# A change to a kernel

A Trainium2 kernel in raw Bass. Each change is traced through the code before it is run; then its result is given, and at the end why.

## The inputs

The reference program's inputs, by name, type and shape:

~~~text
x: float32 [32, 128, 128]
ctx_512: float32 [32, 128, 64]
g_xattn: float32 [1]
g_ffn: float32 [1]
L0_xattn_Wq: float32 [128, 1024]
L0_xattn_Wk: float32 [64, 1024]
L0_xattn_Wv: float32 [64, 1024]
L0_xattn_Wo: float32 [1024, 128]
L0_xattn_bo: float32 [128]
L0_ffn_gate_w: float32 [32, 128]
L0_ffn_gate_bias: float32 [32]
L0_ffn_expert_gate: float32 [32, 64, 128]
L0_ffn_expert_up: float32 [32, 64, 128]
L0_ffn_expert_down: float32 [32, 128, 64]
L0_ffn_shared_gate: float32 [128, 128]
L0_ffn_shared_up: float32 [128, 128]
L0_ffn_shared_down: float32 [128, 128]
~~~

## The kernel

This version passes the check below. Parts that the changes do not touch are left out, as marked.

~~~python
from contextlib import ExitStack
import concourse.bass as bass
from concourse import mybir
F32 = mybir.dt.float32
F32R = mybir.dt.float32r
BF16 = mybir.dt.bfloat16
I32 = mybir.dt.int32
ACT = mybir.ActivationFunctionType
ALU = mybir.AluOpType
AX_X = mybir.AxisListType.X
P = 128
NB = 32
D = 128
HEADS, HD, CD = 16, 64, 64
PAIRS = HEADS // 2
CB = 4
NCH = NB // CB
CT = CB * P
NE, EI = 32, 64
# ... lines 20 to 36 left out
ROUTE_FROM, ROUTE_PLACES = 2 * 3 + 1, 21
HIDS = 5
UPS = 3
WBC_SLOTS = 4
WBC_GROUPS = (UNITS - 1) // 2
WEIGHTS_AT = 14
# ... lines 43 to 50 stand in the diff
            return stack.enter_context(nc.sbuf_tensor(name, shape, dt))
        def sem(name):
            return stack.enter_context(nc.semaphore(name))
# ... lines 54 to 57 left out
        x_sb = sb("x_sb", [P, NB, D])
        ident = sb("ident", [P, P])
# ... lines 60 to 63 left out
        bo_bc = sb("bo_bc", [P, D])
        bo_gated = sb("bo_gated", [P, D])
        area = sb("area", [P, 6, 1024])
# ... lines 67 to 73 stand in the diff
        result, y_t = tokens[:, 2 + HIDS, :], tokens[:, 3 + HIDS, :]
# ... lines 75 to 81 stand in the diff
        bn6 = sb("bn6", [P, 2, CB, 6])
        mean_var = sb("mean_var", [P, 2, CB, 2])
# ... lines 84 to 90 left out
        mean2 = sb("mean2", [P, NB])
        rstd2 = sb("rstd2", [P, NB])
        xn = sb("xn", [P, CB, D])
        xnt_hi = sb("xnt_hi", [P, CT], F32R)
        xnt_lo = sb("xnt_lo", [P, CT], F32R)
        halves = sb("halves", [P, 2, 2 * PAIRS * 2 * P], F32R)
        g_hi, g_lo = (halves[:, i, :].rearrange("p (r h n) -> p r h n", r=2, h=PAIRS) for i in range(2))
        hid_hi, hid_lo = (halves[:, i, 0:SLOTS * CT].rearrange("p (s n) -> p s n", s=SLOTS) for i in range(2))
# ... lines 99 to 105 stand in the diff
        router_w = sb("router_w", [P, NE])
        bias_bc = sb("bias_bc", [P, NE])
        x2t = sb("x2t", [P, CT])
        x2t_hi = sb("x2t_hi", [P, 2, CT], F32R)
        x2t_lo = sb("x2t_lo", [P, 2, CT], F32R)
# ... lines 111 to 119 left out
        weight = sb("weight", [P, CB, NE])
        weight_inv = sb("weight_inv", [P, CB])
# ... lines 122 to 127 stand in the diff
        gate_ps, up_ps, route_ps, y_ps, misc_ps = bank[0:2], bank[2:5], bank[5], bank[6], bank[7]
        x_in = [sem("x_in0"), sem("x_in1")]
        wqk_in, wvo_in, small_in, router_in = sem("wqk_in"), sem("wvo_in"), sem("small_in"), sem("router_in")
        keys_in = [sem(f"keys_in{b}") for b in range(CB)]
        raw_in = [sem(f"raw_in{b}") for b in range(CB)]
        wraw_in = [sem("wraw_in0"), sem("wraw_in1")]
        maxrow_in = [sem("maxrow_in0"), sem("maxrow_in1")]
        result_free = sem("result_free")
        zeroed, const_step, const_ready = sem("zeroed"), sem("const_step"), sem("const_ready")
        neg_zeroed, neg_ready = sem("neg_zeroed"), sem("neg_ready")
        tanh_ready, bo_ready = sem("tanh_ready"), sem("bo_ready")
        fold_done, ahi_ready, alo_ready, c_ready = (
            sem("fold_done"), sem("ahi_ready"), sem("alo_ready"), sem("c_ready"))
        ln_step, xn_ready = [sem("ln_step"), sem("ln2_step")], sem("xn_ready")
        xt_done, xhi_ready, xlo_ready = sem("xt_done"), sem("xhi_ready"), sem("xlo_ready")
        g_done, ghi_ready, glo_ready = sem("g_done"), sem("ghi_ready"), sem("glo_ready")
        ctxhi_ready, ctx_ready = sem("ctxhi_ready"), sem("ctx_ready")
        warm_ready = sem("warm_ready")
        waits_passed, loads_begun = sem("waits_passed"), sem("loads_begun")
        wsplit_hi, wsplit_ready = sem("wsplit_hi"), sem("wsplit_ready")
# ... lines 148 to 155 stand in the diff
        route_step, weight_ready = sem("route_step"), sem("weight_ready")
        wt_done, wt_ready, rows_out = sem("wt_done"), sem("wt_ready"), sem("rows_out")
        wbc_in = [sem(f"wbc_in{slot}") for slot in range(WBC_SLOTS)]
        gate_done, up_done = sem("gate_done"), sem("up_done")
        silu_ready, gated_ready = sem("silu_ready"), sem("gated_ready")
        hid_ready, hidhi_ready, hidlo_ready = sem("hid_ready"), sem("hidhi_ready"), sem("hidlo_ready")
        down_done, yt_ready = sem("down_done"), sem("yt_ready")
        y_done, result_ready = sem("y_done"), sem("result_ready")
        last_lo_ready, halves_out = sem("last_lo_ready"), [sem("half_out0"), sem("half_out1")]
        def wait(eng, s, value):
            if isinstance(value, int) and value <= 0:
                return
            eng.wait_ge(s, value)
        x_dram = x.rearrange("b n d -> n b d")
        out_dram = out.rearrange("b n d -> n b d")
        def pairs_of(h):
            return slice(4 * h, 4 * h + 4)
        def rows(q):
            return slice(q * HD, q * HD + HD)
# ... lines 175 to 193 left out
        def _(sp):
            def wait_first(s, value):
# ... lines 196 to 203 stand in the diff
                        .then_inc(raw_in[b], 16)
            def load_weights(slot, cols):
                sp.dma_start(w_raw[:, slot, :], experts[:, bass.ds(cols, WSTEP)]).then_inc(wraw_in[slot], 16)
            def load_max_row(t, parity, before):
                wait_first(maxt_ready, t + 1)
                wait_first(st_done, 4 * before + 4)
# ... lines 210 to 215 stand in the diff
            sp.dma_start(x_sb[:, 0:CB, :], x_dram[:, 0:CB, :]).then_inc(x_in[0], 16)
            sp.dma_start(wq_pair, wq_t.rearrange("(p r) n -> r p n", r=P)).then_inc(wqk_in, 16)
            sp.wait_ge(zeroed, 2)
# ... lines 219 to 223 left out
            sp.dma_start(wo_pair, wo.rearrange("(p r) n -> r p n", r=P)).then_inc(wvo_in, 16)
# ... lines 225 to 228 left out
            sp.dma_start(bo_bc[:], bo.rearrange("(a n) -> a n", a=1).broadcast_to([P, D])).then_inc(small_in, 16)
# ... lines 230 to 235 left out
            sp.dma_start(router_w[:], router_t).then_inc(router_in, 16)
            sp.dma_start(x_sb[:, CB:NB, :], x_dram[:, CB:NB, :]).then_inc(x_in[1], 16)
            for slot in range(2):
                load_weights(slot, slot * WSTEP)
            sp.wait_ge(const_ready, 1)
            load_max_row(0, 0, -2)
            def attention(c, first, last):
                for b in range(CB):
# ... lines 244 to 250 left out
                    if not (last and b == CB - 1):
                        load_max_row(t + 1, (b + 1) % 2, t - 1)
# ... lines 253 to 258 stand in the diff
                sp.dma_start(rows_dram[bass.ds(c, 1), :, :].rearrange("a e n -> (a e) n"), weight_rows[:])\
                    .then_inc(rows_out, 16)
            def load_group(c, g):
                if g == 0:
                    wait_first(rows_out, 16 * c + 16)
                if g >= WBC_SLOTS:
                    wait_first(hid_ready, UNITS * c + 2 * (g - WBC_SLOTS) + 3)
                elif not isinstance(c, int) or c > 0:
                    wait_first(hid_ready, UNITS * (c - 1) + 2 * (g + WBC_GROUPS - WBC_SLOTS) + 3)
                for i in range(2):
                    picked = rows_dram[bass.ds(c, 1), 4 * g + i:4 * g + i + 3:2, :].broadcast_to([EI, 2, CT])
                    sp.dma_start(wbc[i * EI:(i + 1) * EI, g % WBC_SLOTS, :, :], picked)\
                        .then_inc(wbc_in[g % WBC_SLOTS], 16)
            def store_result(c):
                wait_first(result_ready, c + 1)
                sp.dma_start(out_dram[:, bass.ds(c * CB, CB), :], result.rearrange("p (b d) -> p b d", b=CB))\
                    .then_inc(result_free, 16)
            def experts_of(c, first, last):
                for g in range(WBC_SLOTS, WBC_GROUPS):
                    if g == WBC_GROUPS - 1 and not first:
                        store_result(c - 1)
                    load_group(c, g)
                if not last:
                    store_rows(c + 1)
# ... lines 283 to 290 stand in the diff
            for i in range(2):
                wait_first(result_ready, NCH + i)
                b = CB * (NCH - 1) + i * CB // 2
                sp.dma_start(out_dram[:, b:b + CB // 2, :],
                             result[:, halved(i)].rearrange("p (b d) -> p b d", b=CB // 2)).then_inc(halves_out[i], 16)
            sp.wait_ge(result_free, 16 * NCH)
            for i in range(2):
                sp.wait_ge(halves_out[i], 16)
        @block.gpsimd
        def _(pool):
            nc.gpsimd.memset(wk_diag, 0.0).then_inc(zeroed, 1)
            nc.gpsimd.memset(wv_diag, 0.0).then_inc(zeroed, 1)
            nc.gpsimd.memset(ones_col[:], 1.0).then_inc(const_step, 1)
# ... lines 304 to 309 stand in the diff
            nc.gpsimd.affine_select(out=ident[:], in_=ident[:], compare_op=ALU.not_equal, fill=1.0, base=0,
                                    pattern=[[-1, P]], channel_multiplier=1).then_inc(const_ready, 1)
            def split_context(b, t, c):
                pool.wait_ge(raw_in[b], 32 * c + 32)
                wait(pool, bias_added, t - CB + 1)
                wait(pool, st_done, 4 * (t - CB) + 4)
                nc.gpsimd.tensor_tensor(ctx_hi[:, b, :], ctx_raw[:, b, :], ones_col[:].broadcast_to([P, P]), ALU.mult)\
# ... lines 317 to 320 left out
            def split_weights(slot, t, nth, contexts):
# ... lines 322 to 324 left out
                nc.gpsimd.tensor_tensor(w_hi[:, cols], w_raw[:, slot, :], ones_col[:].broadcast_to([P, WSTEP]),
                                        ALU.mult).then_inc(wsplit_hi, 1)
# ... lines 327 to 329 left out
            def add_bias(t, c):
                pool.wait_ge(xn_ready, CB * (c + 1))
                tile = x_sb[:, bass.ds(t, 1), :].rearrange("p a d -> p (a d)")
                nc.gpsimd.tensor_tensor(tile, tile, bo_gated[:], ALU.add).then_inc(bias_added, 1)
# ... lines 334 to 343 stand in the diff
                        split_context(b, t + CB, c + 1)
            pool.wait_ge(bo_ready, 1)
            pool.wait_ge(x_in[1], 16)
            in_chunks(pool, attention)
            def x2t_low(c, parity):
                pool.wait_ge(x2hi_ready, c + 1)
                nc.gpsimd.tensor_tensor(x2t_lo[:, parity, :], x2t[:], raw(x2t_hi[:, parity, :]), ALU.subtract)\
                    .then_inc(x2lo_ready, 1)
            def experts_low(c, parity, first, last):
                for u in range(UNITS - 1 if last else UNITS):
                    n = UNITS * c + u
                    pool.wait_ge(hidhi_ready, n + 1)
                    wait(pool, down_done, free_of(SLOTS, c, u))
                    nc.gpsimd.tensor_tensor(hid_lo[:, u % SLOTS, :], hid[:, u % HIDS, :], raw(hid_hi[:, u % SLOTS, :]),
# ... lines 358 to 364 stand in the diff
            def xt_high(i):
                act.wait_ge(xt_done, i + 1)
                wait(act, g_done, 8 * i)
                nc.scalar.activation(xnt_hi[:], ut_ps[:], ACT.Copy).then_inc(xhi_ready, 1)
            def g_high(g, ring, banks=range(4)):
                for j in banks:
                    act.wait_ge(g_done, 4 * g + j + 1)
                    wait(act, st_done, 8 * g - 8)
                    nc.scalar.activation(g_hi[:, ring, 2 * j:2 * j + 2, :],
                                         bank[j][:].rearrange("p (h n) -> p h n", h=2), ACT.Copy)\
                        .then_inc(ghi_ready, 1)
            def max_out(t, parity, loads_before):
# ... lines 377 to 387 stand in the diff
                nc.scalar.activation(x2t[:], ps[:], ACT.Copy).then_inc(x2t_ready, 1)
            def x2t_high(c, parity):
                act.wait_ge(x2t_ready, c + 1)
                wait(act, up_done, UNITS * (c - 1))
                nc.scalar.activation(x2t_hi[:, parity, :], x2t[:], ACT.Copy).then_inc(x2hi_ready, 1)
# ... lines 393 to 407 left out
            nc.scalar.activation(bo_gated[:], bo_bc[:], ACT.Copy, scale=tanh_g[:, 0:1]).then_inc(bo_ready, 1)
            g_high(0, 0)
            for i in range(2):
                act.wait_ge(fold_done, i + 3)
                nc.scalar.activation(c_pair[:, 4 * i:4 * i + 4, :], u_ps[i][:].rearrange("p (h n) -> p h n", h=4),
                                     ACT.Copy, scale=tanh_g[:, 0:1]).then_inc(c_ready, 1)
# ... lines 414 to 416 left out
            def exp_of(t, h, q):
                k = 2 * h + q
                act.wait_ge(st_done, 4 * t + k + 1)
                wait(act, u_done, 4 * t + k - 3)
                nc.scalar.activation(probs_t[:, k, :, :], st_ps[q][:].rearrange("p (h n) -> p h n", h=4), ACT.Exp)\
                    .then_inc(exp_ready, 1)
            def attention(c, first, last):
                for b in range(CB):
                    t = CB * c + b
                    exp_of(t, 0, 0)
                    exp_of(t, 0, 1)
# ... lines 428 to 434 stand in the diff
                        else:
                            xt_high(c + 1)
                    if last and b == 2:
# ... lines 438 to 457 stand in the diff
                nc.scalar.activation(hid_hi[:, u % SLOTS, :], hid[:, u % HIDS, :], ACT.Copy).then_inc(hidhi_ready, 1)
            def y_out(c, cols=slice(0, CT)):
                act.wait_ge(down_done, UNITS * (c + 1))
                nc.scalar.activation(y_t[:, cols], y_ps[:, cols], ACT.Copy).then_inc(yt_ready, 1)
            def experts_of(c, parity, first, last):
                for u in range(UNITS):
# ... lines 464 to 466 left out
                    else:
                        wait(act, gated_ready, (UNITS - 1) * c + (u - 2 if u > 0 else 0))
# ... lines 469 to 493 left out
        def _(dve):
            def wait_first(s, value):
                dve.wait_ge(s, value)
                dve.sem_inc(waits_passed, 1)
            def ln_level(which, n, t, level):
# ... lines 499 to 525 left out
                else:
# ... lines 527 to 531 left out
                    if newton_op == 0:
                        ins = nc.vector.tensor_tensor(square, r, r, ALU.mult)
                    elif newton_op == 1:
                        ins = nc.vector.tensor_tensor(product, square, w, ALU.mult)
                    else:
                        ins = nc.vector.scalar_tensor_tensor(better, product, 1.5, r, ALU.add, ALU.mult)
                    ins.then_inc(stepped, 1)
            def ln_apply(n, t):
                dve.wait_ge(ln_step[0], LN_STEPS * (n + 1))
                wait(dve, xt_done, n)
# ... lines 542 to 545 left out
            def ln2_apply(n, t):
                dve.wait_ge(ln_step[1], LN_STEPS * (n + 1))
                wait(dve, xt_done, NCH + n)
                for b in range(CB):
                    nc.vector.tensor_scalar(xn[:, b, :], x_sb[:, bass.ds(t + b, 1), :].rearrange("p a d -> p (a d)"),
                                            mean2[:, bass.ds(t + b, 1)], rstd2[:, bass.ds(t + b, 1)],
                                            ALU.subtract, ALU.mult).then_inc(xn_ready, 1)
            def xt_low(i):
                dve.wait_ge(xhi_ready, i + 1)
                nc.vector.tensor_tensor(xnt_lo[:], ut_ps[:], raw(xnt_hi[:]), ALU.subtract).then_inc(xlo_ready, 1)
            def g_low(g, ring, banks=range(4)):
                for j in banks:
                    dve.wait_ge(ghi_ready, 4 * g + j + 1)
                    nc.vector.tensor_tensor(g_lo[:, ring, 2 * j:2 * j + 2, :],
                                            bank[j][:].rearrange("p (h n) -> p h n", h=2),
                                            raw(g_hi[:, ring, 2 * j:2 * j + 2, :]), ALU.subtract)\
                        .then_inc(glo_ready, 1)
            def take_max(t, parity, h, q, ps=scores_ps):
                dve.wait_ge(smax_done, 4 * t + 2 * h + q + 1)
                wait(dve, maxt_done, t - 1)
                first = q * PAIRS + 4 * h
# ... lines 567 to 583 stand in the diff
                tile = x_sb[:, bass.ds(t, 1), :].rearrange("p a d -> p (a d)")
                nc.vector.tensor_tensor(tile, projected, tile, ALU.add).then_inc(x2_ready, 1)
            def step(ins):
                ins.then_inc(route_step, 1)
# ... lines 588 to 676 left out
            def weights_of(c):
                so_far(c)
                assert counted[0] == ROUTE_STEPS
                wait(dve, wt_done, c)
                nc.vector.scalar_tensor_tensor(weight[:], by_tile(quarter(0)), ROUTED_SCALING,
                                               weight_inv[:].unsqueeze(2).broadcast_to([P, CB, NE]),
                                               ALU.mult, ALU.mult).then_inc(weight_ready, 1)
# ... lines 684 to 687 left out
            def route_chunk_0(a, b):
                for level in route_levels[a:b]:
                    level(0)
# ... lines 691 to 693 left out
            for q in range(2):
                nc.vector.memset(raw(neg_ones[q * HD:q * HD + 1, :]), -1.0).then_inc(neg_ready, 1)
# ... lines 696 to 699 left out
            for i in range(2):
                dve.wait_ge(ahi_ready, i + 1)
                half = slice(4 * i, 4 * i + 4)
                nc.vector.scalar_tensor_tensor(a_lo[:, half, :], scores_ps[i][:].rearrange("p (h n) -> p h n", h=4), SCALE,
                                               raw(a_hi[:, half, :]), ALU.mult, ALU.subtract).then_inc(alo_ready, 1)
            xt_low(0)
            g_low(0, 0)
# ... lines 707 to 709 left out
            g_low(1, 1)
            for h in range(2):
                for q in range(2):
# ... lines 713 to 719 stand in the diff
                    for h in range(2):
                        step_of_chunk = 2 * b + h
# ... lines 722 to 729 stand in the diff
                            if step_of_chunk == 2:
                                ln_apply(c + 1, t - b + CB)
                        if not first:
                            for level in LN2_AT.get(step_of_chunk, ()):
                                ln_level(1, c - 1, t - b - CB, level)
                        if last:
                            if step_of_chunk == 1:
                                ln2_apply(0, 0)
                            if step_of_chunk == 6:
# ... lines 739 to 769 stand in the diff
                at, places, levels = 2 * (u - (c == 0)) + place - ROUTE_FROM, ROUTE_PLACES, len(route_levels) - 1
                if not last and 0 <= at < places:
                    for level in route_levels[1 + at * levels // places:1 + (at + 1) * levels // places]:
                        level(c + 1)
            def result_of(c, half=None):
                cols, batches = slice(0, CT), slice(CB * c, CB * c + CB)
                if half is not None:
                    cols, batches = halved(half), slice(CB * c + half * CB // 2, CB * c + (half + 1) * CB // 2)
# ... lines 778 to 783 left out
            def gate_up(c, u):
# ... lines 785 to 787 left out
                if u == 0:
                    wait(dve, hidlo_ready, free_of(HIDS, c, u))
                    nc.vector.tensor_tensor(hid[:, u % HIDS, :], silu_g[:, u % 2, :], up_ps[u % UPS][:], ALU.mult)\
                        .then_inc(hid_ready, 1)
                else:
                    nc.vector.tensor_tensor(up_ps[u % UPS][:], silu_g[:, u % 2, :], up_ps[u % UPS][:], ALU.mult)\
                        .then_inc(gated_ready, 1)
# ... lines 795 to 800 stand in the diff
                                        ALU.mult).then_inc(hid_ready, 1)
            def experts_of(c, parity, first, last):
                for u in range(UNITS):
                    if u == 0:
                        if not first:
                            weigh_hidden(c - 1, UNITS - 1)
                    gate_up(c, u)
                    levels_at(c, parity, u, 0, first, last)
# ... lines 809 to 823 left out
        def _(pe):
# ... lines 825 to 829 left out
            def transpose_norm(n, ps):
                pe.wait_ge(xn_ready, CB * n + CB)
                for i in range(CB):
                    ins = nc.tensor.transpose(ps[:, i * P:(i + 1) * P], xn[:, i, :], ident[:])
                ins.then_inc(xt_done, 1)
            def g_project(ring, chunk, bank_free):
                pe.wait_ge(xlo_ready, chunk + 1)
                for j in range(4):
                    s, value = bank_free[j // 2]
                    wait(pe, s, value + j % 2)
                    if j % 2 == 0:
                        pe.wait_ge(alo_ready, j // 2 + 1)
                    for i in range(2):
                        p = 2 * j + i
                        cols = slice(ring * 2 * P, (ring + 1) * 2 * P)
                        ins = split_product(bank[j][:, i * 2 * P:(i + 1) * 2 * P],
                                            (a_hi[:, p, :], a_lo[:, p, :]), (xnt_hi[:, cols], xnt_lo[:, cols]))
                    ins.then_inc(g_done, 1)
            def max_scores(t, b, nth, h, ps=scores_ps):
                pe.wait_ge(ghi_ready, 4 * nth + 2 * h + 2)
                if ps is scores_ps:
                    if b % 2 == 0 and h == 0:
                        pe.wait_ge(glo_ready, 4 * nth + 2)
                    wait(pe, max_ready, 4 * t + 2 * h)
                pe.wait_ge(ctx_ready, t + 1)
                cols = slice((b % 2) * P, (b % 2 + 1) * P)
                for i in range(4):
                    for q in range(2):
                        ins = nc.tensor.matmul(ps[q][:, i * P:(i + 1) * P],
                                               g_hi[rows(q), (b // 2) % 2, 4 * h + i, cols], ctx_hi[rows(q), b % CB, :],
                                               start=True, stop=True)
                        if i == 3:
# ... lines 862 to 868 stand in the diff
                if h == 0:
                    pe.wait_ge(maxrow_in[b % 2], 32 * loads)
                    pe.wait_ge(glo_ready, 4 * (nth if projections is None else projections - 1) + 4)
                wait(pe, exp_ready, 4 * t + 2 * h)
                cols = slice((b % 2) * P, (b % 2 + 1) * P)
                for q in range(2):
                    nc.tensor.matmul(st_ps[q][:], ctx_hi[rows(q), b, :], g_hi[rows(q), b // 2, pairs_of(h), cols],
                                     start=True, stop=False)
                for q in range(2):
                    nc.tensor.matmul(st_ps[q][:], ctx_lo[rows(q), b, :], g_hi[rows(q), b // 2, pairs_of(h), cols],
                                     start=False, stop=False)
                for q in range(2):
                    nc.tensor.matmul(st_ps[q][:], ctx_hi[rows(q), b, :], g_lo[rows(q), b // 2, pairs_of(h), cols],
                                     start=False, stop=False)
                for q in range(2):
                    nc.tensor.matmul(st_ps[q][:], neg_ones[rows(q), :], max_rows[rows(q), b % 2, pairs_of(h), :],
                                     start=False, stop=True).then_inc(st_done, 1)
# ... lines 886 to 905 stand in the diff
                    ins = nc.tensor.matmul(ps[:, i * NE:(i + 1) * NE], x2t[:, i * P:(i + 1) * P], router_w[:],
                                           start=True, stop=True)
                ins.then_inc(logits_done, 1)
            def transpose_weights(c, ps):
                pe.wait_ge(weight_ready, c + 1)
                for i in range(CB):
# ... lines 912 to 918 stand in the diff
                ins.then_inc(attn_done, 1)
            def fold(left, right, banks):
                for i in range(2):
                    for j in range(4):
                        p = 4 * i + j
                        ins = nc.tensor.matmul(banks[i][:, j * P:(j + 1) * P], left[:, p, :], right[:, p, :],
                                               start=True, stop=True)
                    ins.then_inc(fold_done, 1)
# ... lines 927 to 929 left out
            pe.wait_ge(warm_ready, 1)
# ... lines 931 to 937 stand in the diff
            pe.wait_ge(wvo_in, 16 * 3)
            fold(wv_diag, wo_pair, u_ps)
# ... lines 940 to 949 left out
            def attention(c, first, last):
                for b in range(CB):
# ... lines 952 to 960 left out
                        transpose_max(t + 1, (b + 1) % 2)
# ... lines 962 to 1003 stand in the diff
            x2_halves = [(x2t_hi[:, i, :], x2t_lo[:, i, :]) for i in range(2)]
            def down(c, u):
# ... lines 1006 to 1008 left out
                else:
                    pe.wait_ge(hidlo_ready, n + 1)
                if u == 0:
                    wait(pe, yt_ready, c)
                split_product(y_ps[:], weight_halves(2, u), (hid_hi[:, u % SLOTS, :], hid_lo[:, u % SLOTS, :]),
                              start=u == 0, stop=u == UNITS - 1).then_inc(down_done, 1)
            def transpose_y(c, half=None):
                pe.wait_ge(yt_ready, c + 1 + (half or 0))
                ps = route_ps if half else misc_ps
                for i in range(CB) if half is None else range(half * CB // 2, (half + 1) * CB // 2):
                    ins = nc.tensor.transpose(ps[:, i * P:(i + 1) * P], y_t[:, i * P:(i + 1) * P], ident[:])
                ins.then_inc(y_done, 1)
            def experts_of(c, parity, first, last):
                for u in range(UNITS):
                    if u == 0:
                        pe.wait_ge(x2lo_ready, c + 1)
# ... lines 1025 to 1031 stand in the diff
                        pe.wait_ge(wt_ready, 1)
                    if u >= LAG:
                        down(c, u - LAG)
                    elif not first:
# ... lines 1036 to 1048 stand in the diff
                            pe.wait_ge(wt_ready, c + 1)
                        else:
                            pe.wait_ge(x2t_ready, c + 2)
# ... lines 1052 to 1062 stand in the diff
                down(NCH - 1, u)
            for i in range(2):
                transpose_y(NCH - 1, i)
def kernel(x, ctx_512, g_xattn, g_ffn, L0_xattn_Wq, L0_xattn_Wk, L0_xattn_Wv, L0_xattn_Wo, L0_xattn_bo,
# ... lines 1067 to 1088 left out
    ins = [nc.dram_tensor(n, a.shape, F32, kind="ExternalInput").ap() for n, a in arrays.items()]
# ... lines 1090 to 1093 left out
~~~

## The check

Each version is built for the chip and then run in the instruction-level simulator with its race detector on. The run must end, and the outputs must be finite and agree with the reference within bounds. A version can fail by a data race, a semaphore race, a deadlock, NaN or inf, wrong values, a read of memory that it has not written, or a refusal by the build. The simulator fills memory that was never written with NaN and refuses most reads of bytes that still belong to an earlier tile. The race detector takes semaphore waits and drains, with what follows from them, as order. Queue order serves between TensorE's matmuls and transposes, except in the row-tile case below; on another engine it does not order a compute instruction's write after an earlier compute instruction's read, whatever the distance. It also counts as data races, when nothing orders them, two engines on one PSUM bank and 32-partition quadrant, reads included; two matmuls from different row tiles of one tiling mode into one bank and quadrant; and two Pool instructions in which different Q7 cores both read or both write the same 16 partitions, the cores being counted from each operand's start partition. A wait on an engine's compute instruction covers its earlier compute instructions. Most reads of SBUF or PSUM bytes last written under another tensor's name are refused, padding included.

## Change 1, to the kernel above

~~~diff
--- before.py
+++ after.py
@@ -43,8 +43,9 @@
 X2_AT = 15
 LN_LEVELS = 5 + 3 * NEWTON_STEPS
 LN_AT = {0: range(0, 9), 1: range(9, 12), 2: range(12, LN_LEVELS)}
-LN2_AT = {4: range(0, 6), 5: range(6, 9), 6: range(9, LN_LEVELS)}
-SEAM = (1, 7, 11, 15, 18, 21)
+LN2_AT = {6: range(0, 6), 7: range(6, LN_LEVELS)}
+SEAM = (1, 7, 13, 21)
+LATE = {NB - 2: 5, NB - 1: 11}
 def build(nc, x, ctx_nat, ctx_t, g_xattn, g_ffn, wq_t, wk_t, wv_t, wo, bo, router_t, router_bias, experts, out):
     with ExitStack() as stack:
         def sb(name, shape, dt=F32):
@@ -67,7 +68,7 @@
         wq_pair, wk_diag, wv_diag, wo_pair = (
             area[:, i, :].rearrange("p (h n) -> p h n", h=PAIRS) for i in range(4))
         probs_t = area[:, 0:2, :].rearrange("p a n -> p (a n)").rearrange("p (k h n) -> p k h n", k=4, h=4)
-        u_norm = area[:, 2:4, :].rearrange("p a (h q d) -> p a h q d", h=PAIRS, q=2)
+        u_even = area[:, 2:4, :].rearrange("p q (h n) -> p q h n", h=2)
         u_t = area[:, 4:6, :].rearrange("p a (h n) -> p a h n", h=PAIRS)
         tokens = area.rearrange("p a n -> p (a n)").rearrange("p (a n) -> p a n", n=CT)
         silu_g, hid = tokens[:, 0:2, :], tokens[:, 2:2 + HIDS, :]
@@ -75,7 +76,12 @@
         a_hi = sb("a_hi", [P, PAIRS, P], F32R)
         a_lo = sb("a_lo", [P, PAIRS, P], F32R)
         c_pair = sb("c_pair", [P, PAIRS, D])
-        ctx_keys = sb("ctx_keys", [P, CB, CD + 1])
+        ctx_keys = sb("ctx_keys", [P, CB, 3 * CD])
+        u_odd = sb("u_odd", [P, 2, 2, CT])
+        u_raw = (u_even, u_odd)
+        sums = sb("sums", [P, 2, HEADS])
+        inverse = sb("inverse", [P, 2, HEADS])
+        inverse_bc = sb("inverse_bc", [P, 2, CT])
         ctx_raw = sb("ctx_raw", [P, CB, P])
         ctx_hi = sb("ctx_hi", [P, CB, P], F32R)
         ctx_lo = sb("ctx_lo", [P, CB, P], F32R)
@@ -99,7 +105,6 @@
         row_max = sb("row_max", [P, 2, HEADS])
         max_t = sb("max_t", [HEADS, 2, P], F32R)
         max_rows = sb("max_rows", [P, 2, PAIRS, P], F32R)
-        inv_sum = sb("inv_sum", [P, 4, 4])
         w_raw = sb("w_raw", [P, 2, WSTEP])
         w_hi = sb("w_hi", [P, WCOLS], F32R)
         w_lo = sb("w_lo", [P, WCOLS], F32R)
@@ -122,6 +127,7 @@
         weight_rows = sb("weight_rows", [NE, CT])
         wbc = sb("wbc", [P, WBC_SLOTS, 2, CT])
         rows_dram = nc.dram_tensor("rows_dram", (NCH, NE, CT), F32, kind="Internal").ap()
+        inverse_dram = nc.dram_tensor("inverse_dram", (2, 2, 2 * CT), F32, kind="Internal").ap()
         bank = [stack.enter_context(nc.psum_tensor(f"bank{i}", [P, 512], F32)) for i in range(8)]
         scores_ps, st_ps, u_ps, ut_ps, small_ps = bank[0:2], bank[2:4], bank[4:6], bank[6], bank[7]
         early_ps = ((bank[6:8], bank[4:6]), (bank[0:2], bank[4:6]))
@@ -148,8 +154,8 @@
         smax_done, max_ready = sem("smax_done"), sem("max_ready")
         maxt_done, maxt_ready = sem("maxt_done"), sem("maxt_ready")
         st_done, exp_ready = sem("st_done"), sem("exp_ready")
-        u_done, inv_ready, norm_ready = sem("u_done"), sem("inv_ready"), sem("norm_ready")
-        ut_done, ut_ready = sem("ut_done"), sem("ut_ready")
+        u_done, u_ready, inverse_ready, norm_ready = sem("u_done"), sem("u_ready"), sem("inverse_ready"), sem("norm_ready")
+        sums_in, inverse_out, inverse_in = sem("sums_in"), sem("inverse_out"), sem("inverse_in")
         bias_added, attn_done, x2_ready = sem("bias_added"), sem("attn_done"), sem("x2_ready")
         x2t_ready, x2hi_ready, x2lo_ready = sem("x2t_ready"), sem("x2hi_ready"), sem("x2lo_ready")
         logits_done, sig_ready = sem("logits_done"), sem("sig_ready")
@@ -196,8 +202,9 @@
                 wait(sp, s, value)
                 sp.sem_inc(loads_begun, 1)
             def load_keys(b, t):
-                sp.dma_start(ctx_keys[:, b, 0:CD], ctx_nat[:, bass.ds(t, 1), :].rearrange("m a d -> m (a d)"))\
-                    .then_inc(keys_in[b], 16)
+                for q in range(2):
+                    sp.dma_start(ctx_keys[:, b, 2 * q * CD:2 * q * CD + CD],
+                                 ctx_nat[:, bass.ds(t, 1), :].rearrange("m a d -> m (a d)")).then_inc(keys_in[b], 16)
             def load_raw(b, tokens):
                 for q in range(2):
                     sp.dma_start(ctx_raw[q * CD:q * CD + CD, b, :], ctx_t[:, bass.ds(tokens, P)])\
@@ -210,6 +217,21 @@
                 for q in range(2):
                     sp.dma_start(raw(max_rows[q * HD:q * HD + 1, parity, :, :]),
                                  raw(max_t[q * PAIRS:(q + 1) * PAIRS, parity, :])).then_inc(maxrow_in[parity], 16)
+            def spread_sums(t, parity):
+                wait_first(u_ready, 4 * t + 4)
+                for q in range(2):
+                    row = CD if q == 0 else 0
+                    sp.dma_start(sums[rows(q), parity, :], u_raw[parity][row:row + 1, q, :, :]).then_inc(sums_in, 16)
+            def store_inverse(t, parity):
+                wait_first(inverse_ready, t + 1)
+                sp.dma_start(inverse_dram[parity].rearrange("q (p n) -> (q p) n", n=HEADS), inverse[:, parity, :])\
+                    .then_inc(inverse_out, 16)
+            def spread_inverse(t, parity):
+                wait_first(inverse_out, 16 * t + 16)
+                wait_first(norm_ready, 2 * t)
+                for q in range(2):
+                    sp.dma_start(inverse_bc[rows(q), :, :].rearrange("p h n -> p (h n)"),
+                                 inverse_dram[parity, q:q + 1, :].broadcast_to([HD, 2 * CT])).then_inc(inverse_in, 16)
             def load_diag(diag, w, q, arrived):
                 sp.dma_start(diag[rows(q), :, q * CD:q * CD + CD],
                              w.rearrange("(p q r) n -> q r p n", q=2, r=HD)[q]).then_inc(arrived, 16)
@@ -253,6 +275,10 @@
                     if not (last and b > 0):
                         wait_first(u_done, 4 * t)
                         load_keys((b - 1) % CB, t - 1 + CB)
+                    if not (first and b == 0):
+                        spread_sums(t - 1, (b - 1) % 2)
+                        store_inverse(t - 1, (b - 1) % 2)
+                        spread_inverse(t - 1, (b - 1) % 2)
             in_chunks(sp, attention)
             def store_rows(c):
                 wait_first(wt_ready, c + 1)
@@ -283,8 +309,13 @@
                     for g in range(WBC_SLOTS):
                         load_group(c + 1, g)
             sp.sem_inc(result_free, 16)
+            spread_sums(NB - 1, (NB - 1) % 2)
             store_rows(0)
-            for g in range(WBC_SLOTS):
+            load_group(0, 0)
+            store_inverse(NB - 1, (NB - 1) % 2)
+            load_group(0, 1)
+            spread_inverse(NB - 1, (NB - 1) % 2)
+            for g in range(2, WBC_SLOTS):
                 load_group(0, g)
             for c in range(NCH):
                 experts_of(c, c == 0, c == NCH - 1)
@@ -304,6 +335,7 @@
             nc.gpsimd.memset(ident[:], 0.0).then_inc(const_step, 1)
             nc.gpsimd.memset(raw(max_rows[:]), 0.0).then_inc(const_ready, 1)
             nc.gpsimd.memset(ctx_keys[:, :, CD:CD + 1], 1.0).then_inc(const_ready, 1)
+            nc.gpsimd.memset(ctx_keys[:, :, CD + 1:2 * CD], 0.0).then_inc(const_ready, 1)
             nc.gpsimd.memset(group_score[:], LOWEST).then_inc(const_ready, 1)
             nc.gpsimd.memset(group_pick[:], LOWEST).then_inc(const_ready, 1)
             pool.wait_ge(const_step, 2)
@@ -334,10 +366,23 @@
             for b in range(CB):
                 split_context(b, b, 0)
             pool.wait_ge(ctx_ready, CB)
-            pool.wait_ge(const_ready, 5)
+            pool.wait_ge(const_ready, 6)
+            def normalise(t, parity, q):
+                nc.gpsimd.tensor_tensor(u_t[rows(q), parity, :, :].rearrange("p i n -> p (i n)"),
+                                        u_raw[parity][rows(q), q, :, :].rearrange("p h n -> p (h n)"),
+                                        inverse_bc[rows(q), :, :].rearrange("p h n -> p (h n)"), ALU.mult)\
+                    .then_inc(norm_ready, 1)
+                pool.wait_ge(norm_ready, 2 * t + q + 1)
+            def normalise_batch(t, parity):
+                pool.wait_ge(inverse_in, 32 * t + 32)
+                wait(pool, attn_done, t - 1)
+                for q in range(2):
+                    normalise(t, parity, q)
             def attention(c, first, last):
                 for b in range(CB):
                     t = CB * c + b
+                    if not (first and b < 2):
+                        normalise_batch(t - 2, b % 2)
                     split_weights(b % 2, t, 2 * c + b // 2, NB if last else t + CB)
                     add_bias(t, c)
                     if not last:
@@ -358,7 +403,13 @@
                                             ALU.subtract).then_inc(hidlo_ready, 1)
                     if u == 4 and not last:
                         x2t_low(c + 1, 1 - parity)
+                    if first and u == 5:
+                        pool.wait_ge(inverse_in, 32 * NB)
+                        pool.wait_ge(attn_done, NB - 2)
+                    if first and u in (5, 7):
+                        normalise(NB - 1, (NB - 1) % 2, (u - 5) // 2)
             x2t_low(0, 0)
+            normalise_batch(NB - 2, NB % 2)
             in_all_chunks(experts_low)
         @block.scalar
         def _(act):
@@ -377,11 +428,11 @@
                 act.wait_ge(maxt_done, t + 1)
                 wait(act, maxrow_in[parity], 32 * loads_before)
                 nc.scalar.activation(max_t[:, parity, :], small_ps[0:HEADS, 0:P], ACT.Copy).then_inc(maxt_ready, 1)
-            def ut_out(t, parity, r):
-                act.wait_ge(ut_done, 2 * t + r + 1)
-                wait(act, attn_done, t - 1)
-                nc.scalar.activation(u_t[:, parity, 4 * r:4 * r + 4, :],
-                                     ut_ps[:].rearrange("p (h n) -> p h n", h=4), ACT.Copy).then_inc(ut_ready, 1)
+            def u_out(t, parity, h, q):
+                act.wait_ge(u_done, 4 * t + 2 * h + q + 1)
+                wait(act, norm_ready, 2 * (t - 1))
+                held = slice(0, CD + 1 if q == 0 else P)
+                nc.scalar.activation(u_raw[parity][held, q, h, :], u_ps[q][held, :], ACT.Copy).then_inc(u_ready, 1)
             def x2t_out(c, ps=misc_ps):
                 act.wait_ge(xt_done, NCH + c + 1)
                 wait(act, x2lo_ready, c)
@@ -428,7 +479,8 @@
                     if not (last and b == CB - 1):
                         max_out(t + 1, (b + 1) % 2, 2 * c + (b - 1) // 2 + 1)
                     if not (first and b == 0):
-                        ut_out(t - 1, (b - 1) % 2, 0)
+                        for q in range(2):
+                            u_out(t - 1, (b - 1) % 2, 1, q)
                     if b == 1:
                         if last:
                             x2t_out(0, ut_ps)
@@ -438,20 +490,20 @@
                         x2t_high(0, 0)
                     exp_of(t, 1, 0)
                     exp_of(t, 1, 1)
-                    if not (first and b == 0):
-                        ut_out(t - 1, (b - 1) % 2, 1)
                     if last and b == 2:
                         sigmoid_high(0, scores_ps[1])
                         sigmoid_low(0, scores_ps[1])
+                    u_out(t, b % 2, 0, 0)
                     if b % 2 == 1 and not last:
                         g_high(2 * c + 2 + b // 2, b // 2)
+                    u_out(t, b % 2, 0, 1)
             def weights_out(c, ps=misc_ps):
                 act.wait_ge(wt_done, c + 1)
                 wait(act, rows_out, 16 * c)
                 nc.scalar.activation(weight_rows[:], ps[0:NE, :], ACT.Copy).then_inc(wt_ready, 1)
             in_chunks(act, attention)
-            for r in range(2):
-                ut_out(NB - 1, (NB - 1) % 2, r)
+            for q in range(2):
+                u_out(NB - 1, (NB - 1) % 2, 1, q)
             def hidden_high(c, u):
                 act.wait_ge(hid_ready, UNITS * c + u + 1)
                 wait(act, down_done, free_of(SLOTS, c, u))
@@ -567,17 +619,10 @@
                 nc.vector.tensor_reduce(row_max[:, parity, first:first + 4],
                                         ps[q][:].rearrange("p (h m) -> p h m", h=4), AX_X, ALU.max)\
                     .then_inc(max_ready, 1)
-            def normalise(t, parity, h, q):
-                k = 2 * h + q
-                u = u_ps[q][:, 0:4 * (CD + 1)].rearrange("p (h d) -> p h d", h=4)
-                dve.wait_ge(u_done, 4 * t + k + 1)
-                wait(dve, inv_ready, 4 * t + k - 3)
-                nc.vector.reciprocal(inv_sum[:, k, :], u[:, :, CD]).then_inc(inv_ready, 1)
-                dve.wait_ge(inv_ready, 4 * t + k + 1)
-                wait(dve, ut_done, 2 * (t - 2) + h + 1)
-                nc.vector.tensor_tensor(u_norm[:, parity, pairs_of(h), q, :], u[:, :, 0:CD],
-                                        inv_sum[:, k, :].unsqueeze(2).broadcast_to([P, 4, CD]), ALU.mult)\
-                    .then_inc(norm_ready, 1)
+            def invert(t, parity):
+                dve.wait_ge(sums_in, 32 * t + 32)
+                wait(dve, inverse_out, 16 * (t - 1))
+                nc.vector.reciprocal(inverse[:, parity, :], sums[:, parity, :]).then_inc(inverse_ready, 1)
             def residual(t, projected=small_ps[:, D:2 * D]):
                 dve.wait_ge(bias_added, t + 1)
                 dve.wait_ge(attn_done, t + 1)
@@ -713,7 +758,7 @@
                     take_max(1, 1, h, q, early_ps[1][h])
             dve.wait_ge(router_in, 32)
             dve.wait_ge(x_in[1], 16)
-            dve.wait_ge(const_ready, 5)
+            dve.wait_ge(const_ready, 6)
             def attention(c, first, last):
                 for b in range(CB):
                     t = CB * c + b
@@ -722,8 +767,8 @@
                         if not (last and b >= 2):
                             for q in range(2):
                                 take_max(t + 2, b % 2, h, q)
-                        if h == 1 and not (first and b < 2):
-                            residual(t - 2)
+                        if h == 1 and not (first and b < 3):
+                            residual(t - 3)
                         if not last:
                             for level in LN_AT.get(step_of_chunk, ()):
                                 ln_level(0, c + 1, t - b + CB, level)
@@ -739,31 +784,27 @@
                                 route_chunk_0(SEAM[0], SEAM[1])
                             if step_of_chunk == 7:
                                 route_chunk_0(SEAM[1], SEAM[2])
-                        for q in range(2):
-                            if h == 1:
-                                if q == 1 and b % 2 == 1 and not last:
-                                    g_low(2 * c + 2 + b // 2, b // 2)
-                                normalise(t, b % 2, 0, q)
-                            elif not (first and b == 0):
-                                normalise(t - 1, (b - 1) % 2, 1, q)
+                        if h == 1 and b % 2 == 1 and not last:
+                            g_low(2 * c + 2 + b // 2, b // 2)
                         if step_of_chunk == 2 and not last:
                             xt_low(c + 1)
                         if step_of_chunk == 5 and last:
                             route_levels[0](0, scores_ps[1])
-                        if step_of_chunk == 7 and last:
-                            route_chunk_0(SEAM[2], SEAM[3])
+                        if h == 1 and not (first and b == 0):
+                            invert(t - 1, (b - 1) % 2)
             in_chunks(dve, attention)
-            for q in range(2):
-                normalise(NB - 1, (NB - 1) % 2, 1, q)
-            route_chunk_0(SEAM[3], SEAM[4])
-            residual(NB - 2)
-            route_chunk_0(SEAM[4], SEAM[5])
+            route_chunk_0(SEAM[2], SEAM[3])
+            residual(NB - 3)
             ln2_apply(1, CB)
-            residual(NB - 1, u_ps[0][:, 0:D])
+            invert(NB - 1, (NB - 1) % 2)
             def levels_at(c, parity, u, place, first, last):
-                if first and place == 1 and u == 1:
+                if first and place == 1:
+                    for t, at in LATE.items():
+                        if u == at:
+                            residual(t, misc_ps[:, 0:D])
+                if c == 1 and place == 1 and u == 1:
                     dve.wait_ge(x2_ready, NB)
-                if first and place == 1 and 1 <= u <= LN_LEVELS:
+                if c == 1 and place == 1 and 1 <= u <= LN_LEVELS:
                     ln_level(1, NCH - 1, NB - CB, u - 1)
                 if routed_at(c, u, 2) and place == 1:
                     route_levels[0](c + 1)
@@ -795,6 +836,8 @@
             def weigh_hidden(c, u):
                 dve.wait_ge(gated_ready, (UNITS - 1) * c + u)
                 wait(dve, hidlo_ready, free_of(HIDS, c, u))
+                if c == 0 and u == 2:
+                    dve.wait_ge(norm_ready, 2 * NB - 2)
                 group, i = divmod(u - 1, 2)
                 dve.wait_ge(wbc_in[group % WBC_SLOTS], 32 * (WBC_GROUPS // WBC_SLOTS * c + group // WBC_SLOTS + 1))
                 nc.vector.tensor_tensor(hid[:, u % HIDS, :], up_ps[u % UPS][:], wbc[:, group % WBC_SLOTS, i, :],
@@ -862,7 +905,7 @@
                             ins.then_inc(smax_done, 1)
             def transpose_max(t, parity):
                 pe.wait_ge(max_ready, 4 * t + 4)
-                wait(pe, x2_ready, t - 3)
+                wait(pe, x2_ready, t - 4)
                 wait(pe, maxt_ready, t)
                 nc.tensor.transpose(small_ps[0:HEADS, 0:P], row_max[:, parity, :], ident[:]).then_inc(maxt_done, 1)
             def scores(t, b, nth, h, loads, projections):
@@ -886,20 +929,12 @@
             def weigh(t, b, h, q, loads):
                 k = 2 * h + q
                 pe.wait_ge(exp_ready, 4 * t + k + 1)
-                wait(pe, norm_ready, 4 * t + k - 1)
+                wait(pe, u_ready, 4 * t + k - 1)
                 if k == 0:
-                    pe.wait_ge(keys_in[b], 16 * loads)
-                for i in range(4):
-                    ins = nc.tensor.matmul(u_ps[q][:, i * (CD + 1):(i + 1) * (CD + 1)],
-                                           probs_t[:, k, i, :], ctx_keys[:, b, :], start=True, stop=True)
-                ins.then_inc(u_done, 1)
-            def transpose_u(t, parity, r):
-                pe.wait_ge(norm_ready, 4 * t + 2 * r + 2)
-                wait(pe, ut_ready, 2 * t + r)
-                for i in range(4):
-                    ins = nc.tensor.transpose(ut_ps[:, i * P:(i + 1) * P],
-                                              u_norm[:, parity, 4 * r + i, :, :].rearrange("p q d -> p (q d)"), ident[:])
-                ins.then_inc(ut_done, 1)
+                    pe.wait_ge(keys_in[b], 32 * loads)
+                keys = ctx_keys[:, b, 0:CD + 1] if q == 0 else ctx_keys[:, b, CD:3 * CD]
+                nc.tensor.matmul(u_ps[q][0:CD + 1 if q == 0 else P, :], keys,
+                                 probs_t[:, k, :, :].rearrange("p i n -> p (i n)"), start=True, stop=True).then_inc(u_done, 1)
             def route(c, ps):
                 pe.wait_ge(x2t_ready, c + 1)
                 for i in range(CB):
@@ -912,7 +947,7 @@
                     ins = nc.tensor.transpose(ps[0:NE, i * P:(i + 1) * P], weight[:, i, :], ident[:])
                 ins.then_inc(wt_done, 1)
             def project_out(t, parity, maxima, ps=small_ps[:, D:2 * D]):
-                pe.wait_ge(ut_ready, 2 * t + 2)
+                pe.wait_ge(norm_ready, 2 * t + 2)
                 pe.wait_ge(maxt_ready, maxima)
                 for p in range(PAIRS):
                     ins = nc.tensor.matmul(ps, u_t[:, parity, p, :], c_pair[:, p, :], start=p == 0, stop=p == PAIRS - 1)
@@ -931,7 +966,7 @@
             keep_busy(WARM_UP)
             pe.wait_ge(wqk_in, 16 * 3)
             fold(wq_pair, wk_diag, scores_ps)
-            pe.wait_ge(const_ready, 5)
+            pe.wait_ge(const_ready, 6)
             transpose_norm(0, ut_ps)
             keep_busy(GAP_1)
             g_project(0, 0, ((glo_ready, -2), (glo_ready, -2)))
@@ -962,42 +997,30 @@
                     if not started:
                         keep_busy(GAP_3, ut_ps)
                     if started:
-                        transpose_u(t - 1, (b - 1) % 2, 0)
                         for q in range(2):
-                            weigh(t - 1, (b - 1) % CB, 1, q, c + 1)
+                            weigh(t - 1, (b - 1) % CB, 1, q, c + (b > 0))
                     if b == 1:
-                        pe.wait_ge(ut_ready, 2 * t - 1)
                         transpose_norm(c + 1, ut_ps)
                     if last and b == 2:
                         route(0, scores_ps[1])
                     if last and b == CB - 1:
-                        pe.wait_ge(x2_ready, t - 2)
-                    if not (first and b < 2):
-                        project_out(t - 2, b % 2, t + 1 if last and b == CB - 1 else t + 2)
+                        pe.wait_ge(x2_ready, t - 3)
+                    if not (first and b < 3):
+                        project_out(t - 3, (b + 1) % 2, t + 1 if last and b == CB - 1 else t + 2)
                     if not (last and b >= 2):
                         max_scores(t + 2, b + 2, 2 * c + (b + 2) // 2, 1)
                     scores(t, b, 2 * c + b // 2, 1, 2 * c + b // 2 + 1, None)
-                    if started:
-                        if b == 1:
-                            if last:
-                                pe.wait_ge(x2t_ready, 1)
-                            else:
-                                pe.wait_ge(xlo_ready, c + 2)
-                        transpose_u(t - 1, (b - 1) % 2, 1)
                     weigh(t, b, 0, 0, c + 1)
                     if b % 2 == 1 and not last:
                         g_project(b // 2, c + 1, ((max_ready, 4 * (t + 2) + 3), (exp_ready, 4 * t + 3)))
                     weigh(t, b, 0, 1, c + 1)
             pe.wait_ge(neg_ready, 2)
             in_chunks(pe, attention)
-            transpose_u(NB - 1, (NB - 1) % 2, 0)
             for q in range(2):
                 weigh(NB - 1, CB - 1, 1, q, NCH)
             pe.wait_ge(exp_ready, 4 * NB)
-            pe.wait_ge(x2_ready, NB - 2)
-            project_out(NB - 2, NB % 2, NB)
-            transpose_u(NB - 1, (NB - 1) % 2, 1)
-            project_out(NB - 1, (NB - 1) % 2, NB, u_ps[0][:, 0:D])
+            pe.wait_ge(x2_ready, NB - 3)
+            project_out(NB - 3, (NB - 3) % 2, NB)
             def weight_halves(kind, u):
                 cols = slice(kind * FW + u * P, kind * FW + (u + 1) * P)
                 return w_hi[:, cols], w_lo[:, cols]
@@ -1025,7 +1048,7 @@
                     wait(pe, silu_ready, free_of(2, c, u))
                     split_product(gate_ps[u % 2][:], weight_halves(0, u), x2_halves[parity]).then_inc(gate_done, 1)
                     if first and u == 2:
-                        pe.wait_ge(x2_ready, NB)
+                        pe.wait_ge(u_ready, 4 * NB)
                     wait(pe, hid_ready, free_of(UPS, c, u))
                     split_product(up_ps[u % UPS][:], weight_halves(1, u), x2_halves[parity]).then_inc(up_done, 1)
                     if first and u == LAG:
@@ -1036,13 +1059,18 @@
                         down(c - 1, UNITS - LAG + u)
                     if u == 0 and first:
                         transpose_weights(0, y_ps)
-                        pe.wait_ge(x2_ready, NB - 1)
+                        pe.wait_ge(x2_ready, NB - 2)
                         transpose_norm(NCH + 1, misc_ps)
+                    for t, at in LATE.items():
+                        if first and u == at - 1:
+                            pe.wait_ge(x2t_ready, 2)
+                            pe.wait_ge(x2_ready, t)
+                            project_out(t, t % 2, NB, misc_ps[:, 0:D])
                     if u == UNITS - 1 and c + 2 < NCH:
                         pe.wait_ge(wt_ready, c + 2)
                         transpose_norm(NCH + c + 2, misc_ps)
                     if routed_at(c, u, 1):
-                        pe.wait_ge(weight_ready if c else x2_ready, c + 1 if c else NB)
+                        pe.wait_ge(weight_ready, c + 1)
                         route(c + 1, route_ps)
                     if u == 5 and not first:
                         if last:
@@ -1052,11 +1080,10 @@
                         transpose_y(c - 1)
                     if u == WEIGHTS_AT and not last:
                         if first:
-                            pe.wait_ge(x2t_ready, 2)
+                            pe.wait_ge(x2_ready, NB)
                         else:
                             pe.wait_ge(result_ready, c)
                         transpose_weights(c + 1, misc_ps)
-            pe.wait_ge(ut_ready, 2 * NB)
             pe.wait_ge(wsplit_ready, NB)
             in_all_chunks(experts_of)
             for u in range(UNITS - LAG, UNITS):
~~~

### Trace

1. The diff in order.
   - Tables: `LN2_AT` moves to steps 6 and 7, `SEAM` shrinks, and `LATE` is {30: 5, 31: 11}.
   - Buffers: `u_norm` becomes `u_even` on `area[:, 2:4]`. `ctx_keys` widens to 192 columns. New are `u_odd`, `sums`, `inverse`, `inverse_bc` and `inverse_dram`; `inv_sum` goes.
   - Semaphores: `u_ready`, `inverse_ready`, `sums_in`, `inverse_out` and `inverse_in` are new. `norm_ready` changes producer. `inv_ready`, `ut_done` and `ut_ready` go.
   - SP: keys are loaded twice (32 per slot), and `spread_sums`, `store_inverse` and `spread_inverse` are added.
   - Pool: one more memset (`const_ready` 6), `normalise` per batch, and the last batch inside `experts_low`.
   - ACT: `ut_out` becomes `u_out`.
   - DVE: `normalise` becomes `invert`, `residual` lags by 3, and there are late residuals.
   - PE: `weigh` writes U transposed, `transpose_u` goes, and `project_out` lags by 3 with two late calls into bank 7.

2. Shapes of `weigh`. For q=0 the stationary operand is columns 0:65, so rows 0..63 are U and row 64 is the sum. For q=1 it is columns 64:192: column 64 (ones) gives row 0, columns 65..127 (zeros) give rows 1..63, and columns 128..191 give rows 64..127. Keys land at `2 * q * CD`, that is 0 and 128. The new memset covers `CD + 1:2 * CD`. All 192 columns are written. The memsets on `const_ready` with the final `affine_select` are six, matching the three raised waits. `spread_sums` takes row 64 for q=0 and row 0 for q=1, as produced.

3. Layout of the inverses. A row of 2x512 sums becomes 64x16 in `sums[rows(q)]`. `"q (p n) -> (q p) n"` with n=16 puts it back flat in `inverse_dram[parity]`, and the broadcast gives each of 64 partitions the 1024 values. `u_t` indexed by pair 4h+i then token matches (h, n) of `u_raw`. The values agree.

4. Counts in `weigh` and `u_out`. For t=5, k=0 the wait is `u_ready` 19. The 19th copy is `u_out(4, 1, 0)`, the last reader of `u_ps[0]`. For k=3 it is 22, which is `u_out(5, 0, 1)`. `u_out(5, ...)` waits `norm_ready` 8, meaning batches 0..3 are normalised, and batch 3 was the last to use `u_odd`. Closed.

5. Can two DMAs in flight meet one wait? SP issues `spread_sums(t)`, then waits `inverse_ready` t+1, which DVE raises only after `sums_in` 32t+32. It waits `inverse_out` 16t+16 before the broadcast. The next broadcast waits `norm_ready` 2(t+1), which follows Pool's wait on `inverse_in` 32t+32. No two generations overlap. The single `inverse_bc` is protected by the same `norm_ready` wait, and `inverse[parity]` by `inverse_out` 16(t-1).

6. Does a cycle form in a middle batch, t=9 (b=1)? SP blocks on `inverse_ready` 9, which DVE raises after `g_low`. `g_low` needs `g_project`, issued after `weigh(9, 1, 0, 0)`, which needs `u_ready` 35, an ACT copy ahead of `exp_of(9, 1, 0)`. `g_project` needs exp 39, which precedes `u_out(9, 1, 0, 0)` on ACT. `u_out(9, ...)` needs `norm_ready` 16, normalise(7), on Pool at the head of batch 9. That needs `inverse_in` 256 from SP in batch 8. `project_out(6)` needs `norm_ready` 14, done in Pool's batch 8. The chain always points backwards. SP lines 244 to 250 are left out, but they stand ahead of the new calls.

7. PSUM without `ut_ready`. `transpose_norm(c + 1, ut_ps)` overwrites bank 6 after `xt_low(c)`; the earlier `g_project` waited `xlo_ready` c+1. Bank 7: `transpose_max(t + 1)` waits `x2_ready` t-3, i.e. residual(t-4), the last reader. At the tail, `transpose_norm(NCH + 1, misc_ps)` waits `x2_ready` 30. `project_out(30)` waits `x2t_ready` 2 and `x2_ready` 30, `project_out(31)` waits 31, and `transpose_weights(1)` waits 32. Bank 4 at u=2 waits `u_ready` 128. These close.

8. Aliases of `area`. `u_even` covers tokens 4..7, so hid slot 2 (token 4) overlaps it. The first such write is `weigh_hidden(0, 2)`, behind `norm_ready` 62, which is batch 30 complete. Batch 31 lives in `u_odd`. `y_t` is token 8, in `u_t` parity 0; it is written after `down_done` UNITS, later on PE than `project_out(30)`. Closed.

9. Pool and its cores. `normalise(t, parity, q)` for q=1 has all operands starting at partition 64. Counted from there, cores 0..3 serve partitions 64..127, whereas in a 128-partition instruction cores 4..7 serve them. The check counts this as a data race unless ordered. The Trainium skill's GPSIMD Engine Reference says consecutive Pool instructions are not a barrier between Q7 cores, and that a wait on the producer's semaphore is needed. Is each q=1 call fenced on both sides?
   - In `normalise_batch`, q=0 comes first (start 0, same cores as its full-width neighbours), then `pool.wait_ge(norm_ready, 2 * t + q + 1)`. That wait covers everything earlier, `split_context` included, so q=1 is ordered. Its own wait fences the next instruction. Closed here, also for `normalise_batch(NB - 2, NB % 2)` after `x2t_low(0, 0)`.
   - In `experts_low` the two halves are split: `if first and u in (5, 7)`. At u=5, q=0 issues and Pool waits `norm_ready` 63. At u=6 and u=7 full-width `hid_lo` instructions follow.

10. The u=7 iteration in full. Pool waits `hidhi_ready` 8, then `down_done` for the slot, then issues the `hid_lo[:, u % SLOTS, :]` subtraction with `.then_inc(hidlo_ready, 1)`. The `u == 4` and `u == 5` branches do not fire. Next comes `normalise(31, 1, 1)`. Both waits stand before the subtraction, and the wait on `norm_ready` 64 stands after the normalise. Nothing on Pool waits `hidlo_ready` 8 between them. The diff prints these lines contiguously, so no unseen wait can be there.

11. Does anything else order the pair? The `inverse_in` and `attn_done` waits were at u=5, before `hid_lo` of u=7 was issued. Cores 4..7 may still be reading `hid` and `hid_hi` and writing `hid_lo` on partitions 64..127 while cores 0..3 read `u_odd` and `inverse_bc` and write `u_t` on the same partitions. The bytes differ, but the stated rule is on partitions and cores. The missing order is in the program on every schedule.

12. Is the point reached? SP needs `wt_ready` 1, then `inverse_ready` 32 from DVE's `invert` ahead of the experts, then `norm_ready` 62 from Pool ahead of `experts_low`. Pool at u=5 gets `inverse_in` 1024 and `attn_done` 30 (`project_out(29)`, before the experts). PE reaches u=7 without `norm_ready` 64, which it wants only at u=10. The code arrives there.

13. Weighing. Layouts, generations, banks and aliases close, and no cycle appears. SBUF use cannot be totalled from the printed lines. The certain fault is the unfenced q=1 normalise at u=7 of chunk 0 against the full-width `hid_lo` before it. The forecast is a data race between two Pool instructions on partitions 64..127.

Verdict before the run: it fails with a data race (chance of passing: 7 in 100).

### Result

The version failed with a data race.

~~~text
RaceCondition: Single-core race (core 0)
READ(x_sb) without proper synchronization with prior op WRITE(x_sb) which is DVE instruction #152, but this READ is only synchronized with DVE instructions through #151.
Prior Instruction I-3590 : DVE TensorTensor out=[dt.float32@x_sb_set:R[DVE_tmp_3595][[4096, 128], [1, 128]]] in=[dt.float32@bank7_set+128:[[512, 128], [1, 128]], dt.float32@x_sb_set:R[DVE_tmp_3595][[4096, 128], [1, 128]]] op=AluOpType.add  update:S[x2_ready]++1
Current Instruction I-3629 : DVE BNStats out=[dt.float32@bn6_set+42:[[48, 128], [1, 6]]] in=[dt.float32@x_sb_set:R[DVE_tmp_3595][[4096, 128], [1, 128]]]  update:S[ln2_step]++1
~~~

## Trying a fix

The write is a `residual`. The read at `bn6` + 42 = 24 + 18 is slot 3 of the second layer norm. In chunk c >= 1, `residual(t - 3)` at step 5 writes batch 4c-1, and `LN2_AT` starts the statistics over 4c-4..4c-1 at step 6. The removed `normalise` ran between them and waited on DVE's own `inv_ready`, which covered the add. `invert` waits `sums_in` and an older `inverse_out`, neither of which follows it, so the removal exposed the read. A repair needs `x2_ready` 4c before level 0. The `LN2_AT` loop is the place, since the late levels have their own wait on `NB`. The same slip, a missing wait on an engine's own work, stands on Pool at u=7, as steps 9 to 11 found: `hidlo_ready` 8 is needed before the q=1 normalise.

~~~diff
--- before.py
+++ after.py
@@ -407,4 +407,6 @@
                         pool.wait_ge(inverse_in, 32 * NB)
                         pool.wait_ge(attn_done, NB - 2)
+                    if first and u == 7:
+                        pool.wait_ge(hidlo_ready, u + 1)
                     if first and u in (5, 7):
                         normalise(NB - 1, (NB - 1) % 2, (u - 5) // 2)
@@ -776,4 +778,6 @@
                                 ln_apply(c + 1, t - b + CB)
                         if not first:
+                            if step_of_chunk == 6:
+                                dve.wait_ge(x2_ready, CB * c)
                             for level in LN2_AT.get(step_of_chunk, ()):
                                 ln_level(1, c - 1, t - b - CB, level)
~~~

At step 6 exactly 4c residuals have been issued, so the DVE wait covers batch 4c-1 and cannot ask for a later one. On Pool, the subtraction of u=7 is the eighth `hidlo_ready` increment and is already issued, so that wait also ends. Neither adds a cycle. The risk left is another DVE dependence in left-out lines that the removed `inv_ready` waits used to cover, or a late fault in the expert part, which this run likely never reached. Chance of passing: 77 in 100.

The patched version passed the check.

The run confirms that the patched version passes, though not on a chip. It does not prove the Pool hunk, which no run tested alone. Both waits supply order that the program lacked. The DVE wait also holds level 0 for batches whose adds came earlier, and the Pool wait gives up the overlap of the u=7 subtraction with the q=1 normalise. Issuing both halves at u=5 would fence the second by the first's own wait.

## Why change 1 failed

The deciding rule is the check's: queue order on DVE is not synchronisation, and only a wait or a drain gives order. In the passing kernel `residual(t - 2)` wrote the last batch in step 3, and the wait on DVE's own later `inv_ready` stood before step 4.

The Trainium skill, on its page "VectorE: DVE Perf Modes", reports stale same-engine reads between two consecutive DVE ops with no semaphore between them, and says that one intervening DVE op removed them. The `invert` reciprocal always stands between here, so a chip would likely read the new bytes, and the DVE wait may do no more there than satisfy the check. That measurement is not a guarantee of order.

The trace in hindsight. The outcome was forecast by another cause. Steps 9 to 11 decided it with the Pool pair at u=7, and the run stopped on DVE. Step 1 listed `LN2_AT` and the lag of 3. Step 7 followed the lag only for bank 7, and no later step set it against the `x_sb` reads that `LN2_AT` places, so step 13's "The certain fault is the unfenced q=1 normalise" missed a race met earlier, in attention.

The Pool doubt holds in the code, and the patched version waits there too. No shown run reported that race.

Step 6, "`g_project` needs exp 39", is short: `value + j % 2` asks for 40 at j=3. That exp also precedes `u_out(9, 1, 0, 0)`, so no cycle follows.

To carry over. When a change deletes waits on an engine's own semaphore, or moves an access past them, find each dependence between two instructions of that engine that those waits covered, a write after a read included. On an engine other than TensorE, check that a wait or a drain, directly or through another engine, still orders the two.
